# Attention phase: the probability-times-V matmuls run one period later, with six probability buffers, one normaliser buffer and re-timed unit follow-up work

A Trainium2 kernel in raw Bass for eight cores, reviewed for correctness before it was run.

## The reference

~~~python
import numpy as np
import jax
import jax.numpy as jnp
def _softmax(x, axis=-1):
    return jax.nn.softmax(x, axis=axis)
def _gelu(x):
    return jax.nn.gelu(x, approximate=True)
def _silu(x):
    return jax.nn.silu(x)
def _sigmoid(x):
    return jax.nn.sigmoid(x)
def _layernorm(x, axis=-1, eps=1e-5):
    m = jnp.mean(x, axis=axis, keepdims=True)
    v = jnp.var(x, axis=axis, keepdims=True)
    return (x - m) / jnp.sqrt(v + eps)
def _scatter_add(tgt, idx, src, axis=0):
    return tgt.at[idx].add(src)
def _segment_sum(src, seg, n):
    return jax.ops.segment_sum(src, seg, n)
kernel_name = 'mk_seq_postln_d1_jaxref_1024_255f34'
def setup_inputs(seed: int = 0):
    np.random.seed(seed)
    _w = jnp.asarray
    def _L0_attn_setup():
        import jax, jax.numpy as jnp
        import numpy as np
        D_MODEL = 1024
        N_HEADS = 16
        D_HEAD = D_MODEL // N_HEADS
        BLOCK = 128
        B, T = (2, 2048)
        def _flash_attention(Q, K, V, block_size, scale):
            Bb, H, Tt, d = Q.shape
            n_blocks = Tt // block_size
            Kb = K.reshape(Bb, H, n_blocks, block_size, d).transpose(2, 0, 1, 3, 4)
            Vb = V.reshape(Bb, H, n_blocks, block_size, d).transpose(2, 0, 1, 3, 4)
            starts = jnp.arange(n_blocks) * block_size
            q_pos = jnp.arange(Tt)
            def step(carry, xs):
                m, l, acc = carry
                kb, vb, st = xs
                scores = scale * jnp.einsum('bhtd,bhsd->bhts', Q, kb)
                kv_pos = st + jnp.arange(block_size)
                future = kv_pos[None, :] > q_pos[:, None]
                scores = jnp.where(future[None, None], -jnp.inf, scores)
                m_new = jnp.maximum(m, jnp.max(scores, axis=-1, keepdims=True))
                p = jnp.exp(scores - m_new)
                corr = jnp.exp(m - m_new)
                l = corr * l + jnp.sum(p, axis=-1, keepdims=True)
                acc = corr * acc + jnp.einsum('bhts,bhsd->bhtd', p, vb)
                return ((m_new, l, acc), None)
            m0 = jnp.full((Bb, H, Tt, 1), -jnp.inf, dtype=jnp.float32)
            l0 = jnp.zeros((Bb, H, Tt, 1), dtype=jnp.float32)
            a0 = jnp.zeros((Bb, H, Tt, d), dtype=jnp.float32)
            (m, l, acc), _ = jax.lax.scan(step, (m0, l0, a0), (Kb, Vb, starts))
            return acc / jnp.maximum(l, 1e-12)
        key = jax.random.key(seed)
        ks = jax.random.split(key, 5)
        x = jax.random.normal(ks[0], (B, T, D_MODEL), dtype=jnp.float32)
        def init_w(k):
            return jax.random.normal(k, (D_MODEL, D_MODEL), dtype=jnp.float32) / np.sqrt(D_MODEL).astype(np.float32)
        return {'x': x, 'Wq': init_w(ks[1]), 'Wk': init_w(ks[2]), 'Wv': init_w(ks[3]), 'Wo': init_w(ks[4])}
    _L0_attn_in = _L0_attn_setup()
    def _L0_ffn_setup():
        import jax, jax.numpy as jnp
        import numpy as np
        DIM = 1024
        HIDDEN = 3072
        SCALE = 1.0 / 127.0
        def _dequant(w_int, dtype):
            return w_int.astype(dtype) * jnp.asarray(SCALE, dtype)
        key = jax.random.key(seed)
        k_x, k_g, k_u, k_d = jax.random.split(key, 4)
        x = jax.random.normal(k_x, (4, 2048, DIM), dtype=jnp.float32)
        w_gate = jax.random.randint(k_g, (HIDDEN, DIM), -127, 128, dtype=jnp.int32)
        w_up = jax.random.randint(k_u, (HIDDEN, DIM), -127, 128, dtype=jnp.int32)
        w_down = jax.random.randint(k_d, (DIM, HIDDEN), -127, 128, dtype=jnp.int32)
        return {'x': x, 'w_gate': w_gate, 'w_up': w_up, 'w_down': w_down}
    _L0_ffn_in = _L0_ffn_setup()
    _d = {
        "L0_attn_x": _L0_attn_in["x"],
        "L0_attn_Wq": _L0_attn_in["Wq"],
        "L0_attn_Wk": _L0_attn_in["Wk"],
        "L0_attn_Wv": _L0_attn_in["Wv"],
        "L0_attn_Wo": _L0_attn_in["Wo"],
        "L0_ffn_w_gate": _L0_ffn_in["w_gate"],
        "L0_ffn_w_up": _L0_ffn_in["w_up"],
        "L0_ffn_w_down": _L0_ffn_in["w_down"],
    }
    _x0 = _d["L0_attn_x"]
    _d["L0_attn_x"] = jax.random.normal(jax.random.fold_in(jax.random.key(seed), 1), (4, 4096, 1024), dtype=_x0.dtype)
    del _x0
    return _d
def reference(L0_attn_x, L0_attn_Wq, L0_attn_Wk, L0_attn_Wv, L0_attn_Wo, L0_ffn_w_gate, L0_ffn_w_up, L0_ffn_w_down):
    def _L0_attn_ref(x, Wq, Wk, Wv, Wo):
        import jax, jax.numpy as jnp
        import numpy as np
        D_MODEL = 1024
        N_HEADS = 16
        D_HEAD = D_MODEL // N_HEADS
        BLOCK = 128
        B, T = (2, 2048)
        def _flash_attention(Q, K, V, block_size, scale):
            Bb, H, Tt, d = Q.shape
            n_blocks = Tt // block_size
            Kb = K.reshape(Bb, H, n_blocks, block_size, d).transpose(2, 0, 1, 3, 4)
            Vb = V.reshape(Bb, H, n_blocks, block_size, d).transpose(2, 0, 1, 3, 4)
            starts = jnp.arange(n_blocks) * block_size
            q_pos = jnp.arange(Tt)
            def step(carry, xs):
                m, l, acc = carry
                kb, vb, st = xs
                scores = scale * jnp.einsum('bhtd,bhsd->bhts', Q, kb)
                kv_pos = st + jnp.arange(block_size)
                future = kv_pos[None, :] > q_pos[:, None]
                scores = jnp.where(future[None, None], -jnp.inf, scores)
                m_new = jnp.maximum(m, jnp.max(scores, axis=-1, keepdims=True))
                p = jnp.exp(scores - m_new)
                corr = jnp.exp(m - m_new)
                l = corr * l + jnp.sum(p, axis=-1, keepdims=True)
                acc = corr * acc + jnp.einsum('bhts,bhsd->bhtd', p, vb)
                return ((m_new, l, acc), None)
            m0 = jnp.full((Bb, H, Tt, 1), -jnp.inf, dtype=jnp.float32)
            l0 = jnp.zeros((Bb, H, Tt, 1), dtype=jnp.float32)
            a0 = jnp.zeros((Bb, H, Tt, d), dtype=jnp.float32)
            (m, l, acc), _ = jax.lax.scan(step, (m0, l0, a0), (Kb, Vb, starts))
            return acc / jnp.maximum(l, 1e-12)
        Bx, Tx, _ = x.shape
        scale = 1.0 / np.sqrt(D_HEAD).astype(np.float32)
        def proj(W):
            y = jnp.einsum('btm,nm->btn', x, W)
            return y.reshape(Bx, Tx, N_HEADS, D_HEAD).transpose(0, 2, 1, 3)
        Q, K, V = (proj(Wq), proj(Wk), proj(Wv))
        O = _flash_attention(Q.astype(jnp.float32), K.astype(jnp.float32), V.astype(jnp.float32), BLOCK, scale)
        O = O.astype(x.dtype).transpose(0, 2, 1, 3).reshape(Bx, Tx, D_MODEL)
        return jnp.einsum('btm,nm->btn', O, Wo)
    def _L0_ffn_ref(x, w_gate, w_up, w_down):
        import jax, jax.numpy as jnp
        import numpy as np
        DIM = 1024
        HIDDEN = 3072
        SCALE = 1.0 / 127.0
        def _dequant(w_int, dtype):
            return w_int.astype(dtype) * jnp.asarray(SCALE, dtype)
        wg = _dequant(w_gate, x.dtype)
        wu = _dequant(w_up, x.dtype)
        wd = _dequant(w_down, x.dtype)
        gate = jnp.einsum('bsd,hd->bsh', x, wg)
        up = jnp.einsum('bsd,hd->bsh', x, wu)
        h = jax.nn.silu(gate) * up
        return jnp.einsum('bsh,dh->bsd', h, wd)
    x = L0_attn_x
    x = _layernorm(x + _L0_attn_ref(x, L0_attn_Wq, L0_attn_Wk, L0_attn_Wv, L0_attn_Wo), axis=-1)
    x = _layernorm(x + _L0_ffn_ref(x, L0_ffn_w_gate, L0_ffn_w_up, L0_ffn_w_down), axis=-1)
    return x
~~~

## The kernel before

This version passed the check below.

~~~python
import numpy as np
import ml_dtypes
from contextlib import ExitStack
import concourse.bass as bass
import concourse.mybir as mybir
from concourse.bass_utils import run_bass_kernel_spmd
F32 = mybir.dt.float32
BF16 = mybir.dt.bfloat16
I32 = mybir.dt.int32
AF = mybir.ActivationFunctionType
AX = mybir.AxisListType
ALU = mybir.AluOpType
SBUF_BASE = 16512
FULL_CFG = dict(D=1024, NH=16, DH=64, HID=3072, T=4096, B=4,
                SCALE=0.125, QSCALE=1.0 / 127.0, EPS=1e-5)
def _own_blocks(cfg, parity):
    return [2 * j + parity for j in range(cfg["T"] // 256)]
def _key_blocks(cfg, parity):
    out = []
    for g in range(cfg["T"] // 1024):
        out += [8 * g + 2 * j + parity for j in range(4)]
        out += [8 * g + 2 * j + 1 - parity for j in range(4)]
    return out
def preload_table_set(nc, set_name):
    from concourse.hw_specs import get_activation_tables
    names = list(get_activation_tables(nc.m.arch))
    idx = names.index(set_name)
    return nc.scalar.add_instruction(mybir.InstLoadActFuncSet(
        name=nc.get_next_instruction_name(), act_func_set_id=idx, ins=[], outs=[]))
class Sem:
    def __init__(self, stack, nc, name):
        self.h = stack.enter_context(nc.semaphore(name))
        self.n = 0
    def inc(self, instr, k=1):
        instr.then_inc(self.h, k)
        self.n += k
        return self.n
def wait(engine, sem, value):
    if value > 0:
        engine.wait_ge(sem.h, value)
def bank_steps(g):
    steps = []
    for kb in range(8 * g):
        steps.append(([(kb, 0, 512, 0)], None))
    own, oth = 8 * g, 8 * g + 4
    for base, m in ((own, 0), (oth, 1)):
        steps.append(([(base, 0, 512, 0)], (m, 1)))
    for base, m in ((own, 0), (oth, 1)):
        steps.append(([(base + 1, 128, 384, 0), (base + 3, 384, 128, 384)], (m, 384)))
    steps.append(([(own + 2, 256, 256, 0), (oth + 2, 256, 256, 256)], (2, 256)))
    return steps
def build_program(cfg):
    D, NH, HID, T = cfg["D"], cfg["NH"], cfg["HID"], cfg["T"]
    NCH = D // 128
    NHC = HID // 128
    TOWN = T // 2
    NTS = T // 512
    NBANK = TOWN // 512
    NPASS = NH // 2
    NTT = TOWN // 128
    NWB = 4
    NPT = 4
    NOS = 3
    QS = cfg["QSCALE"]
    VW = 4 * 65
    EPS = float(cfg["EPS"])
    nc = bass.Bass("TRN2", target_bir_lowering=False, num_devices=1)
    pe, dve, act, pool, sp_q = nc.tensor, nc.vector, nc.scalar, nc.gpsimd, nc.sync
    xP = nc.dram_tensor("xP", [NTS, 128, NCH * 512], F32, kind="ExternalInput").ap()
    xtok = nc.dram_tensor("xtok", [TOWN, D], F32, kind="ExternalInput").ap()
    wqP = nc.dram_tensor("wqP", [NPASS, 128, NCH * 128], F32, kind="ExternalInput").ap()
    wkP = nc.dram_tensor("wkP", [NPASS, 128, NCH * 128], F32, kind="ExternalInput").ap()
    wvP = nc.dram_tensor("wvP", [NPASS // 2, 128, NCH * 256], F32, kind="ExternalInput").ap()
    woP = nc.dram_tensor("woP", [128, NCH * D], F32, kind="ExternalInput").ap()
    wguP = nc.dram_tensor("wguP", [NHC, 128, 2 * D], I32, kind="ExternalInput").ap()
    wdP = nc.dram_tensor("wdP", [128, NHC * D], I32, kind="ExternalInput").ap()
    maskd = nc.dram_tensor("maskd", [128, 3 * 512], BF16, kind="ExternalInput").ap()
    identd = nc.dram_tensor("identd", [128, 128], BF16, kind="ExternalInput").ap()
    selfd = nc.dram_tensor("selfd", [128, 4], F32, kind="ExternalInput").ap()
    yout = nc.dram_tensor("yout", [TOWN, D], F32, kind="ExternalOutput").ap()
    linvd = nc.dram_tensor("linvd", [NPASS * NBANK, 1024], F32, kind="Internal").ap()
    wgub = nc.dram_tensor("wgub", [NHC, 128, 2 * D], BF16, kind="Internal").ap()
    wdb = nc.dram_tensor("wdb", [128, NHC * D], BF16, kind="Internal").ap()
    KB = 1024
    st = ExitStack()
    with st:
        def region(offset):
            at = [SBUF_BASE + offset]
            def place(name, shape, dtype):
                size = {F32: 4, BF16: 2}[dtype]
                for n in shape[1:]:
                    size *= n
                t = nc.alloc_sbuf_tensor_at(name, shape, dtype, offset=at[0])
                at[0] += (size + 31) // 32 * 32
                return t
            return place
        A0, B0, C0 = 0, 64 * KB, 112 * KB
        D0 = C0 + 58 * KB
        F0 = D0 + 28 * KB
        at_a = region(A0)
        xb = [at_a(f"xb{i}", [128, NCH * 512], BF16) for i in range(NTS)]
        at_a = region(A0)
        x1 = [at_a(f"x1_{t}", [128, D], F32) for t in range(NTT)]
        at_b = region(B0)
        ofm = at_b("ofm", [128, NCH * TOWN], BF16)
        wkb = [at_b(f"wkb{i}", [128, NCH * 128], BF16) for i in range(2)]
        wqb = [at_b(f"wqb{i}", [128, NCH * 128], BF16) for i in range(2)]
        wvb = [at_b(f"wvb{i}", [128, NCH * 256], BF16) for i in range(2)]
        at_b = region(B0 + 32 * KB)
        wob = at_b("wob", [128, NCH * D], BF16)
        at_b = region(B0)
        wd = at_b("wd", [128, NHC * D], BF16)
        at_c = region(C0)
        kbuf = [at_c(f"kbuf{i}", [128, T], BF16) for i in range(2)]
        qbuf = [at_c(f"qbuf{i}", [128, TOWN], BF16) for i in range(2)]
        vbuf = [at_c(f"vbuf{i}", [128, 32 * VW], BF16) for i in range(2)]
        at_c = region(C0)
        x1T = [at_c(f"x1T{i}", [128, NCH * 512], BF16) for i in range(4)]
        wgu = [at_c(f"wgu{i}", [128, 2 * D], BF16) for i in range(NWB)]
        ybf = [at_c(f"ybf{i}", [128, D], BF16) for i in range(3)]
        sgb = [at_c(f"sgb{i}", [128, 512], BF16) for i in range(2)]
        at_d = region(D0)
        pt = [at_d(f"pt{i}", [128, 1024], BF16) for i in range(NPT)]
        ostg = [at_d(f"ostg{i}", [65, 1024], F32) for i in range(NOS)]
        lb = [at_d(f"lb{i}", [64, 1024], F32) for i in range(2)]
        at_d = region(D0)
        hbuf = at_d("hbuf", [128, NHC * 512], BF16)
        at_f = region(F0)
        sq = at_f("sq", [128, 2048], BF16)
        mk = at_f("mk", [128, 3 * 512], BF16)
        ident = at_f("ident", [128, 128], BF16)
        onesb = at_f("onesb", [128, 32], BF16)
        onesf = at_f("onesf", [128, 128], F32)
        self4 = at_f("self4", [128, 4], F32)
        epsc = at_f("epsc", [128, 1], F32)
        cbias = [at_f(f"cbias{i}", [128, 1], F32) for i in range(2)]
        red = at_f("red", [128, 4], F32)
        e8 = at_f("e8", [128, 8], F32)
        kq = at_f("kq", [128, 4], F32)
        lcol = [at_f(f"lcol{i}", [128, 8], F32) for i in range(4)]
        rcol = [at_f(f"rcol{i}", [128, 8], F32) for i in range(4)]
        st6 = [at_f(f"st6_{i}", [128, 12], F32) for i in range(2)]
        mv = [at_f(f"mv{t}", [128, 8], F32) for t in range(NTT)]
        s_pe = Sem(st, nc, "s_pe")
        s_dve = Sem(st, nc, "s_dve")
        s_act = Sem(st, nc, "s_act")
        s_ini = Sem(st, nc, "s_ini")
        s_xb = [Sem(st, nc, f"s_xb{i}") for i in range(NTS)]
        s_wk = [Sem(st, nc, f"s_wk{i}") for i in range(2)]
        s_wq = [Sem(st, nc, f"s_wq{i}") for i in range(2)]
        s_wv = [Sem(st, nc, f"s_wv{i}") for i in range(2)]
        s_lc = [Sem(st, nc, f"s_lc{i}") for i in range(4)]
        s_lw = [Sem(st, nc, f"s_lw{i}") for i in range(4)]
        s_lb = [Sem(st, nc, f"s_lb{i}") for i in range(2)]
        s_wo = Sem(st, nc, "s_wo")
        s_x1 = [Sem(st, nc, f"s_x1{i}") for i in range(4)]
        s_wg = [Sem(st, nc, f"s_wg{i}") for i in range(NWB)]
        s_wd = [Sem(st, nc, f"s_wd{i}") for i in range(6)]
        s_out = Sem(st, nc, "s_out")
        s_cv = Sem(st, nc, "s_cv")
        s_ini.inc(sp_q.dma_start(mk[:, :], maskd), 16)
        s_ini.inc(sp_q.dma_start(ident[:, :], identd), 16)
        s_ini.inc(sp_q.dma_start(self4[:, :], selfd), 16)
        dve.memset(onesb[:, :], 1.0)
        dve.memset(onesf[:, :], 1.0)
        dve.memset(epsc[:, :], EPS)
        for i in range(2):
            ones_at = vbuf[i][:, :].rearrange("p (k c) -> p k c", c=65)[:, :, 64:65]
            s_dve.inc(dve.memset(ones_at, 1.0))
        preset = s_dve.n
        preload_table_set(nc, "natural_log_exp_and_others")
        wk_at, wq_at, wv_at = {}, {}, {}
        def load_wk(p):
            wk_at[p] = s_wk[p % 2].inc(pool.dma_start(wkb[p % 2][:, :], wkP[p]), 16)
        def load_wq(p):
            wq_at[p] = s_wq[p % 2].inc(pool.dma_start(wqb[p % 2][:, :], wqP[p]), 16)
        def load_wv(v):
            wv_at[v] = s_wv[v % 2].inc(pool.dma_start(wvb[v % 2][:, :], wvP[v]), 16)
        def load_x(ts):
            s_xb[ts].inc(pool.dma_start(xb[ts][:, :], xP[ts]), 16)
        load_wk(0)
        load_x(0)
        load_wq(0)
        load_wv(0)
        for ts in range(1, NTS):
            load_x(ts)
        load_wk(1)
        load_wq(1)
        load_wv(1)
        att_ps = ExitStack()
        sps = [att_ps.enter_context(nc.psum_tensor(f"sps{i}", [128, 1024], F32))
               for i in range(2)]
        ops = att_ps.enter_context(nc.psum_tensor("ops", [65, 1024], F32))
        pp = [att_ps.enter_context(nc.psum_tensor(f"pp{i}", [128, 512], F32))
              for i in range(2)]
        pp_free = [0, 0]
        pp_turn = [0]
        def next_pp():
            i = pp_turn[0] % 2
            pp_turn[0] += 1
            return i
        k_ready, q_ready, v_ready, c_ready = {}, {}, {}, {}
        def k_group(p, ts):
            i = next_pp()
            wait(pe, s_dve, pp_free[i])
            wait(pe, s_wk[p % 2], wk_at[p])
            wait(pe, s_xb[ts], 16)
            for c in range(NCH):
                mm = pe.matmul(pp[i][:, :], wkb[p % 2][:, c * 128:(c + 1) * 128],
                               xb[ts][:, c * 512:(c + 1) * 512],
                               start=(c == 0), stop=(c == NCH - 1))
                if c < NCH - 1:
                    yield 1.0
            s_pe.inc(mm)
            wait(dve, s_pe, s_pe.n)
            s_dve.inc(dve.tensor_copy(kbuf[p % 2][:, ts * 512:(ts + 1) * 512], pp[i][:, :]))
            pp_free[i] = s_dve.n
            k_ready[p] = s_dve.n
            yield 1.0
        def q_group(p, g):
            i = next_pp()
            wait(pe, s_dve, pp_free[i])
            wait(pe, s_wq[p % 2], wq_at[p])
            wait(pe, s_xb[2 * g], 16)
            for c in range(NCH):
                mm = pe.matmul(pp[i][:, :], wqb[p % 2][:, c * 128:(c + 1) * 128],
                               xb[2 * g][:, c * 512:(c + 1) * 512],
                               start=(c == 0), stop=(c == NCH - 1))
                if c < NCH - 1:
                    yield 1.0
            s_pe.inc(mm)
            wait(dve, s_pe, s_pe.n)
            s_dve.inc(dve.tensor_scalar_mul(qbuf[p % 2][:, g * 512:(g + 1) * 512],
                                            pp[i][:, :], cfg["SCALE"]))
            pp_free[i] = s_dve.n
            q_ready[p] = s_dve.n
            yield 1.0
        def v_group(v, ts, half):
            i = next_pp()
            wait(pe, s_dve, pp_free[i])
            wait(pe, s_wv[v % 2], wv_at[v])
            wait(pe, s_xb[ts], 16)
            for b in range(2):
                t0 = (2 * half + b) * 128
                for c in range(NCH):
                    mm = pe.matmul(pp[i][:, b * 256:(b + 1) * 256],
                                   xb[ts][:, c * 512 + t0:c * 512 + t0 + 128],
                                   wvb[v % 2][:, c * 256:(c + 1) * 256],
                                   start=(c == 0), stop=(c == NCH - 1))
                    if b == 0 or c < NCH - 1:
                        yield 0.52
            s_pe.inc(mm)
            wait(dve, s_pe, s_pe.n)
            kb = ts * 4 + half * 2
            dst = vbuf[v % 2][:, kb * VW:(kb + 2) * VW].rearrange(
                "p (k c) -> p k c", c=65)[:, :, 0:64]
            src = pp[i][:, :].rearrange("p (k c) -> p k c", c=64)
            s_dve.inc(dve.tensor_copy(dst, src))
            pp_free[i] = s_dve.n
            v_ready[v] = s_dve.n
            yield 0.52
        sq_free = [0]
        sq_at = [0, 0]
        nrm_at = [0, 0, 0]
        act_c = [0]
        e8_free = [0]
        def squares(p, part):
            src = (kbuf[p % 2][:, 0:2048], kbuf[p % 2][:, 2048:4096], qbuf[p % 2][:, :])[part]
            wait(dve, s_dve, max(k_ready[p], q_ready.get(p, 0)))
            wait(dve, s_pe, sq_free[0])
            for h in range(2):
                s_dve.inc(dve.tensor_mul(sq[:, h * 1024:(h + 1) * 1024],
                                         src[:, h * 1024:(h + 1) * 1024],
                                         src[:, h * 1024:(h + 1) * 1024]))
            sq_at[0] = s_dve.n
        def norms(p, part):
            i = next_pp()
            wait(pe, s_dve, max(pp_free[i], sq_at[0], preset))
            for j in range(4):
                mm = pe.matmul(pp[i][32 * j:32 * j + 32, :], onesb[:, :],
                               sq[:, j * 512:(j + 1) * 512], start=True, stop=True)
            s_pe.inc(mm)
            sq_free[0] = s_pe.n
            wait(dve, s_pe, s_pe.n)
            s_dve.inc(dve.reduce_max(red[:, part:part + 1], pp[i][:, :], axis=AX.X))
            pp_free[i] = s_dve.n
            nrm_at[part] = s_dve.n
        def spread(p):
            wait(dve, s_ini, s_ini.n)
            wait(dve, s_dve, s_dve.n)
            wait(dve, s_pe, e8_free[0])
            s_dve.inc(dve.tensor_max(red[:, 0:1], red[:, 0:1], red[:, 1:2]))
            wait(dve, s_dve, s_dve.n)
            dve.tensor_scalar_mul(e8[:, 0:4], self4[:, :], red[:, 0:1])
            s_dve.inc(dve.tensor_scalar_mul(e8[:, 4:8], self4[:, :], red[:, 2:3]))
            sq_at[1] = s_dve.n
        def gather_max(p):
            i = next_pp()
            wait(pe, s_dve, max(pp_free[i], sq_at[1]))
            e8_free[0] = s_pe.inc(pe.matmul(pp[i][:, 0:8], onesf[:, :], e8[:, :],
                                            start=True, stop=True))
            wait(dve, s_pe, s_pe.n)
            wait(dve, s_act, act_c[0])
            s_dve.inc(dve.reduce_max(kq[:, 0:2], pp[i][:, 0:8].rearrange(
                "p (a b) -> p a b", a=2), axis=AX.X))
            pp_free[i] = s_dve.n
            sq_at[1] = s_dve.n
        def roots(p):
            wait(act, s_dve, sq_at[1])
            s_act.inc(act.activation(kq[:, 2:4], kq[:, 0:2], AF.Ln))
            wait(act, s_act, s_act.n)
            act_c[0] = s_act.inc(act.activation(kq[:, 0:2], kq[:, 2:4], AF.Exp, scale=0.5))
            wait(dve, s_act, s_act.n)
            c_ready[p] = s_dve.inc(dve.scalar_tensor_tensor(
                cbias[p % 2][:, 0:1], kq[:, 0:1], -1.0, kq[:, 1:2],
                op0=ALU.mult, op1=ALU.mult))
        def bound(p):
            squares(p, 0)
            yield 0.5
            norms(p, 0)
            squares(p, 1)
            yield 1.5
            norms(p, 1)
            squares(p, 2)
            yield 1.5
            norms(p, 2)
            spread(p)
            yield 1.5
            gather_max(p)
            yield 0.5
            roots(p)
            yield 0.0
        def together(groups, stages):
            for g in groups:
                yield from g
                cost = next(stages, None)
                if cost is not None:
                    yield cost
            for cost in stages:
                yield cost
        def proj_kq(p):
            for ts in range(NTS):
                yield from k_group(p, ts)
                if ts % 2 == 1:
                    yield from q_group(p, ts // 2)
            if p + 2 < NPASS:
                wait(pool, s_pe, s_pe.n)
                load_wk(p + 2)
                load_wq(p + 2)
        def filler(p):
            if p + 1 >= NPASS:
                return
            v = (p + 2) // 2
            yield from proj_kq(p + 1)
            groups = []
            if 2 * v < NPASS:
                lo = 0 if p % 2 == 0 else NTS // 2
                groups = [v_group(v, ts, h) for ts in range(lo, lo + NTS // 2) for h in range(2)]
            yield from together(groups, bound(p + 1))
            if p % 2 == 1 and v + 1 < NPASS // 2:
                wait(pool, s_pe, s_pe.n)
                load_wv(v + 1)
        def filler_cost(p):
            if p + 1 >= NPASS:
                return 0.0
            cost = 12 * 8 + 5.5
            if 2 * ((p + 2) // 2) < NPASS:
                cost += 8 * 16 * 0.52
            return cost
        for ts in range(NTS):
            for _ in k_group(0, ts):
                pass
            if ts % 2 == 0:
                for _ in q_group(0, ts // 2):
                    pass
            if ts < NTS - 1:
                for h in range(2):
                    for _ in v_group(0, ts, h):
                        pass
            if ts == NTS // 2:
                squares(0, 0)
            if ts == NTS // 2 + 1:
                norms(0, 0)
        wait(pool, s_pe, s_pe.n)
        load_wk(2)
        load_wq(2)
        work = filler(0)
        rate = [filler_cost(0) / 68.0]
        credit = [0.0]
        def fill(least):
            if credit[0] < least:
                return
            while credit[0] > 0:
                cost = next(work, None)
                if cost is None:
                    credit[0] = 0.0
                    return
                credit[0] -= cost
        def ahead(units):
            for _ in range(units):
                next(work)
        squares(0, 1)
        for _ in v_group(0, NTS - 1, 0):
            pass
        norms(0, 1)
        squares(0, 2)
        for _ in v_group(0, NTS - 1, 1):
            pass
        norms(0, 2)
        spread(0)
        ahead(8)
        gather_max(0)
        ahead(4)
        roots(0)
        plan = []
        for p in range(NPASS):
            for g in range(NBANK):
                bs = bank_steps(g)
                for n, (segs, mask) in enumerate(bs):
                    plan.append(dict(p=p, g=g, unit=p * NBANK + g, segs=segs, mask=mask,
                                     first=(n == 0), last=(n == len(bs) - 1),
                                     opens=(g == 0 and n == 0)))
        exp_at = {}
        pt_at = {}
        pv_at = {}
        evac_at = [0]
        pending = []
        wo_ready = {}
        def scores(j):
            s = plan[j]
            p, g = s["p"], s["g"]
            buf = sps[j % 2]
            kt, qt = kbuf[p % 2], qbuf[p % 2]
            if j >= 2:
                wait(pe, s_act, exp_at[j - 2])
            if s["opens"]:
                wait(pe, s_dve, max(k_ready[p], q_ready[p]))
            for kb, q0, w, so in s["segs"]:
                for h in range(2):
                    r = slice(64 * h, 64 * h + 64)
                    mm = pe.matmul(buf[:, h * 512 + so:h * 512 + so + w],
                                   kt[r, kb * 128:kb * 128 + 128],
                                   qt[r, g * 512 + q0:g * 512 + q0 + w],
                                   start=True, stop=True)
            s_pe.inc(mm)
            wait(act, s_pe, s_pe.n)
            if s["opens"]:
                wait(act, s_dve, c_ready[p])
            exp_at[j] = s_act.inc(act.activation(pt[j % NPT][:, :], buf[:, :], AF.Exp,
                                                 bias=cbias[p % 2][:, 0:1]))
            pt_at[j] = (s_act, s_act.n)
        def masks(j):
            s = plan[j]
            if s["mask"] is None:
                return
            kind, stride = s["mask"]
            wait(dve, s_act, exp_at[j])
            if j == 0:
                wait(dve, s_ini, s_ini.n)
            t = pt[j % NPT][:, :]
            m = mk[:, kind * 512:(kind + 1) * 512]
            if stride == 1:
                tv = t.rearrange("p (h q) -> p h q", h=2)[:, :, 0:128]
                mv_ = m[:, 0:256].rearrange("p (h q) -> p h q", h=2)
            else:
                tv = t.rearrange("p (h b q) -> p h b q", h=2, q=128)[:, :, 0:4:stride // 128, :]
                mv_ = m.rearrange("p (h b q) -> p h b q", h=2, q=128)
            s_dve.inc(dve.tensor_mul(tv, tv, mv_))
            pt_at[j] = (s_dve, s_dve.n)
        def values(j, half_turn, turn_of_heads):
            s = plan[j]
            p = s["p"]
            vt = vbuf[(p // 2) % 2]
            if half_turn == 0:
                wait(pe, pt_at[j][0], pt_at[j][1])
                if s["first"]:
                    wait(pe, s_dve, evac_at[0])
                if s["opens"]:
                    wait(pe, s_dve, v_ready[p // 2])
            for kb, q0, w, so in s["segs"]:
                for half in range(2):
                    h = half ^ turn_of_heads
                    r = slice(64 * half, 64 * half + 64)
                    c0 = kb * VW + (2 * (p % 2) + h) * 65
                    mm = pe.matmul(ops[:, h * 512 + q0:h * 512 + q0 + w],
                                   vt[r, c0:c0 + 65],
                                   pt[j % NPT][r, h * 512 + so:h * 512 + so + w],
                                   start=(s["first"] and half_turn == 0),
                                   stop=(s["last"] and half_turn == 1),
                                   skip_group_check=True)
            pv_at[j] = s_pe.inc(mm)
        ostg_free = [0] * NOS
        lb_free = [0, 0]
        def unit_out(u, j):
            o = ostg[u % NOS]
            wait(dve, s_pe, pv_at[j])
            wait(dve, s_dve, ostg_free[u % NOS])
            evac_at[0] = s_dve.inc(dve.tensor_copy(o[:, :], ops[:, :]))
            i = u % 4
            wait(sp_q, s_dve, s_dve.n)
            s_lc[i].inc(sp_q.dma_start(lcol[i][:, :], o[64:65, :]), 16)
        def unit_recip(u):
            i = u % 4
            wait(dve, s_lc[i], s_lc[i].n)
            wait(dve, s_lw[i], s_lw[i].n)
            s_dve.inc(dve.reciprocal(rcol[i][:, :], lcol[i][:, :]))
            wait(sp_q, s_dve, s_dve.n)
            s_lw[i].inc(sp_q.dma_start(
                linvd[u:u + 1, :].rearrange("o (p f) -> (o p) f", f=8), rcol[i][:, :]), 16)
            wait(sp_q, s_lw[i], s_lw[i].n)
            k = u % 2
            wait(sp_q, s_dve, lb_free[k])
            s_lb[k].inc(sp_q.dma_start(
                lb[k][:, :], linvd[u:u + 1, :].partition_broadcast(64)), 16)
        def unit_scale(u):
            k = u % 2
            p, g = u // NBANK, u % NBANK
            o = ostg[u % NOS]
            wait(dve, s_lb[k], s_lb[k].n)
            for h in range(2):
                s_dve.inc(dve.tensor_mul(
                    ofm[64 * h:64 * h + 64, p * TOWN + g * 512:p * TOWN + g * 512 + 512],
                    o[0:64, h * 512:(h + 1) * 512], lb[k][:, h * 512:(h + 1) * 512]))
            ostg_free[u % NOS] = s_dve.n
            lb_free[k] = s_dve.n
            wo_ready[u] = s_dve.n
        def settle(now):
            while pending and pending[0][0] <= now:
                pending.pop(0)[1]()
        pieces = [(wgub[n], wguP[n]) for n in range(NHC)]
        pieces += [(wdb[:, n * 2 * D:(n + 1) * 2 * D], wdP[:, n * 2 * D:(n + 1) * 2 * D])
                   for n in range(NHC // 2)]
        def convert_piece():
            if pieces:
                to, of = pieces.pop(0)
                wait(pool, s_pe, s_pe.n)
                s_cv.inc(pool.dma_start(to, of), 16)
        def wo_load(n):
            s_wo.inc(pool.dma_start(wob[:, n * 2 * D:(n + 1) * 2 * D],
                                    woP[:, n * 2 * D:(n + 1) * 2 * D]), 16)
        def x1_load(t):
            s_x1[t // 4].inc(pool.dma_start(x1[t][:, :], xtok[t * 128:(t + 1) * 128, :]), 16)
        def look_ahead(j):
            nonlocal work
            if j >= NJ:
                return
            s = plan[j]
            if s["opens"] and j > 0:
                for _ in work:
                    pass
                p = s["p"]
                work = filler(p)
                rate[0] = filler_cost(p) / 67.0
                credit[0] = 0.0
            scores(j)
        def finished(j):
            done = plan[j]
            if done["last"]:
                u = done["unit"]
                unit_out(u, j)
                pending.append((j + 6, lambda u=u: unit_recip(u)))
                pending.append((j + 16, lambda u=u: unit_scale(u)))
                pending.sort(key=lambda e: e[0])
            if done["p"] < NPASS - 1:
                if j % 13 == 12:
                    convert_piece()
            else:
                n = j - (NJ - 68)
                if n < 8 and n % 2 == 0:
                    wait(pool, s_pe, s_pe.n)
                    wo_load(n // 2)
                elif n >= 8 and n % 3 == 0 and n // 3 - 3 < NTT:
                    wait(pool, s_pe, s_pe.n)
                    x1_load(n // 3 - 3)
        NJ = len(plan)
        periods = []
        for j in range(NJ):
            if periods and len(periods[-1]) == 1 and plan[periods[-1][0]]["unit"] == plan[j]["unit"]:
                periods[-1].append(j)
            else:
                periods.append([j])
        periods.append([])
        AT_END = 7.5
        scores(0)
        scores(1)
        before = []
        for n, now in enumerate(periods):
            heads = n % 2
            if before:
                wait(pe, s_pe, pv_at[before[-1]])
            for j in before:
                values(j, 1, heads)
                finished(j)
            if now and plan[now[0]]["first"]:
                steps = len(bank_steps(plan[now[0]]["g"]))
                share = max(0.0, rate[0] * steps - AT_END) / ((steps + 1) // 2)
            for j in now:
                look_ahead(j + 2)
                masks(j)
                if plan[j]["first"] and j > 0:
                    credit[0] += AT_END
                    fill(0.1)
                values(j, 0, heads)
                settle(j)
            credit[0] += share
            fill(1.0)
            before = now
        att_pe = s_pe.n
        att_act = s_act.n
        att_dve = s_dve.n
        att_ps.close()
        dps = [[st.enter_context(nc.psum_tensor(f"dps{i}_{h}", [128, 512], F32))
                for h in range(2)] for i in range(2)]
        ups = [st.enter_context(nc.psum_tensor(f"ups{i}", [128, 512], F32)) for i in range(2)]
        gps = st.enter_context(nc.psum_tensor("gps", [128, 512], F32))
        tps = st.enter_context(nc.psum_tensor("tps", [128, 1024], BF16))
        dps_free = [[(s_act, att_act)] * 2, [(s_act, att_act)] * 2]
        tps_free = [(s_dve, att_dve)]
        ybf_free = [att_pe] * 3
        ybf_at = {}
        x1T_at = {}
        def moments(t, h, ready):
            xv = x1[t][:, h * 512:(h + 1) * 512]
            wait(dve, s_dve, ready)
            s_dve.inc(dve.bn_stats(st6[t % 2][:, 6 * h:6 * h + 6], xv))
        def mean_var(t):
            m = mv[t]
            wait(dve, s_dve, s_dve.n)
            s_dve.inc(dve.bn_aggr(m[:, 0:2], st6[t % 2][:, :]))
            wait(dve, s_dve, s_dve.n)
            return s_dve.inc(dve.tensor_scalar_mul(m[:, 4:5], m[:, 0:1], -1.0))
        def rstd_shift(t, ready):
            m = mv[t]
            wait(act, s_dve, ready)
            s_act.inc(act.activation(m[:, 5:6], m[:, 1:2], AF.Ln, bias=epsc[:, 0:1]))
            wait(act, s_act, s_act.n)
            s_act.inc(act.activation(m[:, 2:3], m[:, 5:6], AF.Exp, scale=-0.5))
            wait(act, s_act, s_act.n)
            s_act.inc(act.activation(m[:, 3:4], m[:, 4:5], AF.Identity, scale=m[:, 2:3]))
            wait(act, s_act, s_act.n)
        def out_proj(t):
            g, i = t // 4, t % 2
            if t % 4 == 0:
                wait(pe, s_dve, max(wo_ready[p * NBANK + g] for p in range(NPASS)))
                if t == 0:
                    wait(pe, s_wo, s_wo.n)
            for h in range(2):
                wait(pe, dps_free[i][h][0], dps_free[i][h][1])
                for kc in range(NCH):
                    mm = pe.matmul(dps[i][h][:, :],
                                   ofm[:, kc * TOWN + t * 128:kc * TOWN + t * 128 + 128],
                                   wob[:, kc * D + h * 512:kc * D + h * 512 + 512],
                                   start=(kc == 0), stop=(kc == NCH - 1))
                s_pe.inc(mm)
                wait(dve, s_pe, s_pe.n)
                if h == 0:
                    wait(dve, s_x1[t // 4], s_x1[t // 4].n)
                xv = x1[t][:, h * 512:(h + 1) * 512]
                s_dve.inc(dve.tensor_add(xv, dps[i][h][:, :], xv))
                dps_free[i][h] = (s_dve, s_dve.n)
                moments(t, h, s_dve.n)
            ready = mean_var(t)
            rstd_shift(t, ready)
            wait(act, s_pe, ybf_free[t % 3])
            ybf_at[t] = s_act.inc(act.activation(ybf[t % 3][:, :], x1[t][:, :], AF.Identity,
                                                 bias=mv[t][:, 3:4], scale=mv[t][:, 2:3]))
        def turn(t):
            g, k = t // 4, t % 4
            wait(pe, s_act, ybf_at[t])
            wait(pe, tps_free[0][0], tps_free[0][1])
            for c in range(NCH):
                mm = pe.transpose(tps[:, c * 128:(c + 1) * 128],
                                  ybf[t % 3][:, c * 128:(c + 1) * 128], ident[:, :])
            ybf_free[t % 3] = s_pe.inc(mm)
            wait(act, s_pe, s_pe.n)
            dst = x1T[g][:, :].rearrange("p (c q) -> p c q", c=NCH)[:, :, k * 128:(k + 1) * 128]
            src = tps[:, :].rearrange("p (c q) -> p c q", c=NCH)
            x1T_at[g] = s_act.inc(act.copy(dst, src))
            tps_free[0] = (s_act, s_act.n)
        wgu_free = [att_pe] * NWB
        wgu_at = {}
        wgu_next = [0]
        def load_wgu():
            n = wgu_next[0]
            if n >= NBANK * NHC:
                return
            i = n % NWB
            wait(pool, s_pe, wgu_free[i])
            wgu_at[n] = s_wg[i].inc(pool.dma_start(wgu[i][:, :], wgub[n % NHC]), 16)
            wgu_next[0] += 1
        wd_next = [0]
        def load_wd():
            n = wd_next[0]
            if n < 6:
                s_wd[n].inc(pool.dma_start(wd[:, n * 4 * D:(n + 1) * 4 * D],
                                           wdb[:, n * 4 * D:(n + 1) * 4 * D]), 16)
                wd_next[0] += 1
        wait(pool, s_cv, s_cv.n)
        for _ in range(NWB):
            load_wgu()
        LAG = 2
        for t in range(NTT + LAG):
            if t == 2:
                settle(NJ + 100)
                ofm_done = s_dve.n
            if t >= LAG:
                turn(t - LAG)
            if t < NTT:
                out_proj(t)
            if t == NTT - 1:
                wait(pool, s_pe, s_pe.n)
        gps_free = [0]
        ups_free = [0, 0]
        sgb_free = [0, 0]
        h_at = {}
        h_free = [0]
        def gate_up(g):
            xt = x1T[g]
            wait(pe, s_act, x1T_at[g])
            for hc in range(NHC):
                n = g * NHC + hc
                i = n % NWB
                j = hc % 2
                wait(pe, s_wg[i], wgu_at[n])
                wait(pe, s_act, gps_free[0])
                if n == 0:
                    wait(pe, s_dve, max(pp_free))
                for c in range(NCH):
                    mm = pe.matmul(gps[:, :], wgu[i][:, c * 128:(c + 1) * 128],
                                   xt[:, c * 512:(c + 1) * 512],
                                   start=(c == 0), stop=(c == NCH - 1))
                g_done = s_pe.inc(mm)
                wait(pe, s_dve, ups_free[j])
                for c in range(NCH):
                    mm = pe.matmul(ups[j][:, :], wgu[i][:, D + c * 128:D + (c + 1) * 128],
                                   xt[:, c * 512:(c + 1) * 512],
                                   start=(c == 0), stop=(c == NCH - 1))
                wgu_free[i] = s_pe.inc(mm)
                wait(act, s_pe, g_done)
                wait(act, s_dve, sgb_free[j])
                gps_free[0] = s_act.inc(act.activation(sgb[j][:, :], gps[:, :], AF.Silu, scale=QS))
                wait(dve, s_pe, max(wgu_free[i], h_free[0]))
                wait(dve, s_act, s_act.n)
                h_at[hc] = s_dve.inc(dve.scalar_tensor_tensor(
                    hbuf[:, hc * 512:(hc + 1) * 512], ups[j][:, :], QS * QS, sgb[j][:, :],
                    op0=ALU.mult, op1=ALU.mult))
                ups_free[j] = s_dve.n
                sgb_free[j] = s_dve.n
                load_wgu()
                if hc % 2 == 0:
                    load_wd()
        ln2_ready = {}
        def finish_tile(t):
            rstd_shift(t, ln2_ready[t])
            if t == NTT - 1:
                both = s_act.n
                s_act.inc(act.activation(x1[t][:, 0:512], x1[t][:, 0:512], AF.Identity,
                                         bias=mv[t][:, 3:4], scale=mv[t][:, 2:3]))
                wait(sp_q, s_act, s_act.n)
                s_out.inc(sp_q.dma_start(yout[t * 128:(t + 1) * 128, 0:512],
                                         x1[t][:, 0:512]), 16)
                wait(dve, s_act, both)
                s_dve.inc(dve.tensor_scalar(x1[t][:, 512:D], x1[t][:, 512:D], mv[t][:, 2:3],
                                            mv[t][:, 3:4], ALU.mult, ALU.add))
                wait(sp_q, s_dve, s_dve.n)
                s_out.inc(sp_q.dma_start(yout[t * 128:(t + 1) * 128, 512:D],
                                         x1[t][:, 512:D]), 16)
                return
            s_act.inc(act.activation(x1[t][:, :], x1[t][:, :], AF.Identity,
                                     bias=mv[t][:, 3:4], scale=mv[t][:, 2:3]))
            wait(sp_q, s_act, s_act.n)
            s_out.inc(sp_q.dma_start(yout[t * 128:(t + 1) * 128, :], x1[t][:, :]), 16)
        def down(g):
            preload_table_set(nc, "natural_log_exp_and_others")
            for k in range(4):
                t = 4 * g + k
                i = t % 2
                for h in range(2):
                    wait(pe, dps_free[i][h][0], dps_free[i][h][1])
                    for hc in range(NHC):
                        if k == 0 and h == 0:
                            wait(pe, s_dve, h_at[hc])
                            if g == 0 and hc % 4 == 0:
                                wait(pe, s_wd[hc // 4], 16)
                        mm = pe.matmul(dps[i][h][:, :],
                                       hbuf[:, hc * 512 + k * 128:hc * 512 + k * 128 + 128],
                                       wd[:, hc * D + h * 512:hc * D + h * 512 + 512],
                                       start=(hc == 0), stop=(hc == NHC - 1))
                    s_pe.inc(mm)
                    wait(dve, s_pe, s_pe.n)
                    xv = x1[t][:, h * 512:(h + 1) * 512]
                    wait(dve, s_act, ybf_at[t])
                    s_dve.inc(dve.scalar_tensor_tensor(xv, xv, mv[t][:, 2:3], dps[i][h][:, :],
                                                       op0=ALU.mult, op1=ALU.add))
                    dps_free[i][h] = (s_dve, s_dve.n)
                    moments(t, h, s_dve.n)
                ln2_ready[t] = mean_var(t)
                if g > 0:
                    finish_tile(t - 4)
                if g == NBANK - 1:
                    finish_tile(t)
            h_free[0] = s_pe.n
        for g in range(NBANK):
            preload_table_set(nc, "silu_and_others")
            gate_up(g)
            down(g)
        wait(sp_q, s_out, s_out.n)
    return nc
def make_core_inputs(cfg, x, wq, wk, wv, wo, wg, wu, wd):
    bf = ml_dtypes.bfloat16
    tril = np.triu(np.ones((128, 128), np.float32))
    D, HID, T = cfg["D"], cfg["HID"], cfg["T"]
    nch, nhc, npass = D // 128, HID // 128, cfg["NH"] // 2
    def rows_by_chunk(w, cols):
        n = w.shape[0] // cols
        return np.ascontiguousarray(
            w.T.reshape(nch, 128, n, cols).transpose(2, 1, 0, 3)).reshape(n, 128, nch * cols)
    wqP = rows_by_chunk(wq, 128)
    wkP = rows_by_chunk(wk, 128)
    wvP = rows_by_chunk(wv, 256)
    woP = np.ascontiguousarray(
        wo.T.reshape(nch, 128, D).transpose(1, 0, 2)).reshape(128, nch * D)
    wguP = np.ascontiguousarray(np.concatenate(
        [rows_by_chunk(wg, 128), rows_by_chunk(wu, 128)], axis=2))
    wdP = np.ascontiguousarray(
        wd.T.reshape(nhc, 128, D).transpose(1, 0, 2)).reshape(128, nhc * D)
    identv = np.eye(128, dtype=np.float32).astype(bf)
    selfv = np.zeros((128, 4), np.float32)
    for s in range(4):
        selfv[32 * s, s] = 1.0
    in_maps = []
    for c in range(2 * cfg["B"]):
        b, H = c // 2, c % 2
        cols = np.concatenate([np.arange(g * 128, (g + 1) * 128) for g in _own_blocks(cfg, H)])
        keys = np.concatenate([np.arange(g * 128, (g + 1) * 128) for g in _key_blocks(cfg, H)])
        xk = x[b][keys]
        xP = np.ascontiguousarray(
            xk.reshape(T // 512, 512, nch, 128).transpose(0, 3, 2, 1)).reshape(
                T // 512, 128, nch * 512)
        other = np.full((128, 128), float(H), np.float32)
        maskv = np.concatenate([tril] * 4 + [other] * 4 + [tril, other] * 2, axis=1).astype(bf)
        in_maps.append(dict(
            xP=xP, xtok=np.ascontiguousarray(x[b][cols]), wqP=wqP, wkP=wkP, wvP=wvP,
            woP=woP, wguP=wguP, wdP=wdP, maskd=maskv, identd=identv, selfd=selfv))
    return in_maps
def assemble_output(cfg, results):
    T, D, B = cfg["T"], cfg["D"], cfg["B"]
    out = np.empty((B, T, D), np.float32)
    for c, r in enumerate(results):
        b, H = c // 2, c % 2
        cols = np.concatenate([np.arange(g * 128, (g + 1) * 128) for g in _own_blocks(cfg, H)])
        out[b, cols, :] = np.asarray(r["yout"])
    return out
def kernel(L0_attn_x, L0_attn_Wq, L0_attn_Wk, L0_attn_Wv, L0_attn_Wo,
           L0_ffn_w_gate, L0_ffn_w_up, L0_ffn_w_down):
    cfg = FULL_CFG
    x = np.ascontiguousarray(np.asarray(L0_attn_x, dtype=np.float32))
    in_maps = make_core_inputs(
        cfg, x,
        np.asarray(L0_attn_Wq, np.float32), np.asarray(L0_attn_Wk, np.float32),
        np.asarray(L0_attn_Wv, np.float32), np.asarray(L0_attn_Wo, np.float32),
        np.asarray(L0_ffn_w_gate, np.int32), np.asarray(L0_ffn_w_up, np.int32),
        np.asarray(L0_ffn_w_down, np.int32))
    nc = build_program(cfg)
    res = run_bass_kernel_spmd(nc, in_maps, core_ids=list(range(2 * cfg["B"])))
    return assemble_output(cfg, res.results)
~~~

## The change

The change lets the tensor engine run further behind the exponentials. A step's first half-turn of value matmuls is issued one period after its mask, and the second half-turn one period after that, so the tensor engine should seldom wait on ScalarE or VectorE. Six `pt` buffers carry the longer lifetime; the space comes from reducing `lb` to one buffer. The reciprocal and scaling of each finished unit are re-timed against the current step (`tick`) so that one `lb` is enough, and projection filler is placed in front of the first value matmuls of a new bank.

~~~diff
--- before.py
+++ after.py
@@ -58,9 +58,9 @@
     NBANK = TOWN // 512
     NPASS = NH // 2
     NTT = TOWN // 128
     NWB = 4
-    NPT = 4
+    NPT = 6
     NOS = 3
     QS = cfg["QSCALE"]
     VW = 4 * 65
     EPS = float(cfg["EPS"])
@@ -121,9 +121,9 @@
         sgb = [at_c(f"sgb{i}", [128, 512], BF16) for i in range(2)]
         at_d = region(D0)
         pt = [at_d(f"pt{i}", [128, 1024], BF16) for i in range(NPT)]
         ostg = [at_d(f"ostg{i}", [65, 1024], F32) for i in range(NOS)]
-        lb = [at_d(f"lb{i}", [64, 1024], F32) for i in range(2)]
+        lb = [at_d("lb0", [64, 1024], F32)]
         at_d = region(D0)
         hbuf = at_d("hbuf", [128, NHC * 512], BF16)
         at_f = region(F0)
         sq = at_f("sq", [128, 2048], BF16)
@@ -150,9 +150,9 @@
         s_wq = [Sem(st, nc, f"s_wq{i}") for i in range(2)]
         s_wv = [Sem(st, nc, f"s_wv{i}") for i in range(2)]
         s_lc = [Sem(st, nc, f"s_lc{i}") for i in range(4)]
         s_lw = [Sem(st, nc, f"s_lw{i}") for i in range(4)]
-        s_lb = [Sem(st, nc, f"s_lb{i}") for i in range(2)]
+        s_lb = [Sem(st, nc, "s_lb0")]
         s_wo = Sem(st, nc, "s_wo")
         s_x1 = [Sem(st, nc, f"s_x1{i}") for i in range(4)]
         s_wg = [Sem(st, nc, f"s_wg{i}") for i in range(NWB)]
         s_wd = [Sem(st, nc, f"s_wd{i}") for i in range(6)]
@@ -489,9 +489,9 @@
                                    stop=(s["last"] and half_turn == 1),
                                    skip_group_check=True)
             pv_at[j] = s_pe.inc(mm)
         ostg_free = [0] * NOS
-        lb_free = [0, 0]
+        lb_free = [0]
         def unit_out(u, j):
             o = ostg[u % NOS]
             wait(dve, s_pe, pv_at[j])
             wait(dve, s_dve, ostg_free[u % NOS])
@@ -507,14 +507,14 @@
             wait(sp_q, s_dve, s_dve.n)
             s_lw[i].inc(sp_q.dma_start(
                 linvd[u:u + 1, :].rearrange("o (p f) -> (o p) f", f=8), rcol[i][:, :]), 16)
             wait(sp_q, s_lw[i], s_lw[i].n)
-            k = u % 2
+            k = 0
             wait(sp_q, s_dve, lb_free[k])
             s_lb[k].inc(sp_q.dma_start(
                 lb[k][:, :], linvd[u:u + 1, :].partition_broadcast(64)), 16)
         def unit_scale(u):
-            k = u % 2
+            k = 0
             p, g = u // NBANK, u % NBANK
             o = ostg[u % NOS]
             wait(dve, s_lb[k], s_lb[k].n)
             for h in range(2):
@@ -557,10 +557,11 @@
             done = plan[j]
             if done["last"]:
                 u = done["unit"]
                 unit_out(u, j)
-                pending.append((j + 6, lambda u=u: unit_recip(u)))
-                pending.append((j + 16, lambda u=u: unit_scale(u)))
+                late = (6, 13) if done["g"] == NBANK - 1 else (8, 18)
+                pending.append((tick[0] + late[0], lambda u=u: unit_recip(u)))
+                pending.append((tick[0] + late[1], lambda u=u: unit_scale(u)))
                 pending.sort(key=lambda e: e[0])
             if done["p"] < NPASS - 1:
                 if j % 13 == 12:
                     convert_piece()
@@ -578,34 +579,41 @@
             if periods and len(periods[-1]) == 1 and plan[periods[-1][0]]["unit"] == plan[j]["unit"]:
                 periods[-1].append(j)
             else:
                 periods.append([j])
-        periods.append([])
+        periods += [[], []]
         AT_END = 7.5
         scores(0)
         scores(1)
-        before = []
+        begun, fresh = [], []
+        tick = [0]
         for n, now in enumerate(periods):
             heads = n % 2
-            if before:
-                wait(pe, s_pe, pv_at[before[-1]])
-            for j in before:
+            tick[0] = now[0] if now else NJ
+            if begun:
+                wait(pe, s_pe, pv_at[begun[-1]])
+            for j in begun:
                 values(j, 1, heads)
                 finished(j)
             if now and plan[now[0]]["first"]:
                 steps = len(bank_steps(plan[now[0]]["g"]))
                 share = max(0.0, rate[0] * steps - AT_END) / ((steps + 1) // 2)
+            new_bank = bool(fresh) and plan[fresh[0]]["first"] and fresh[0] > 0
+            if not new_bank:
+                for j in fresh:
+                    values(j, 0, heads)
             for j in now:
                 look_ahead(j + 2)
                 masks(j)
-                if plan[j]["first"] and j > 0:
-                    credit[0] += AT_END
-                    fill(0.1)
-                values(j, 0, heads)
                 settle(j)
+            if new_bank:
+                credit[0] += AT_END
             credit[0] += share
             fill(1.0)
-            before = now
+            if new_bank:
+                for j in fresh:
+                    values(j, 0, heads)
+            begun, fresh = fresh, now
         att_pe = s_pe.n
         att_act = s_act.n
         att_dve = s_dve.n
         att_ps.close()
~~~

## The check

The check is the build for the chip, then a run in the instruction-level simulator with its race detector on. The run must end, and the outputs must be finite and agree with the reference within bounds. The ways it can end:

A. it passes
B. a data race: two accesses to the same memory (SBUF, PSUM or DRAM) that nothing orders, a PSUM bank conflict among them
C. a semaphore race: a wait that different increments can meet, or an increment or clear that is not ordered with a wait and can change what the wait sees
D. deadlock or hang: instructions wait on each other for ever, whether the build finds the cycle, the simulator stops, or the run times out
E. NaN or inf turns up in an output or on the way
F. wrong values: finite, but they differ from the reference by more than the check allows
G. a read of memory that was never written or still holds another tile's data, or an access out of bounds
H. the build refuses the kernel: no space, an operand or instruction that the hardware rules do not allow, or a check of the builder such as low-precision accumulation
I. the chip stops the program with an error

## The review, before the run

**SBUF space.** `pt` takes 6 × 2 KB, `ostg` 3 × 4 KB and `lb` 4 KB, which is exactly the 28 KB between `D0` and `F0`. `hbuf` (24 KB) overlays `pt` and `ostg`. Its first write waits on `wgu_free`, behind PE work that waited on `wo_ready[31]`. Safe.

**`pt` reuse.** ACT writes `pt[j % NPT]` in `scores(j)`, called as `look_ahead(j + 2)`, so slot `(j+2)%6` last held step j-4.
- Both halves of `values(j-4)` must be issued on PE before that score matmul, whose semaphore the exp waits for.
- With `now=[a,a+1]`, `begun` is at worst `[a-4,a-3]`, and its second half-turn opens the period.
- Periods of one step (units have 5, 13, 21 or 29 steps) only make this looser.
- The first trips agree: `scores(6)` follows `values(0,1)`, `scores(8)` follows `values(2,1)`, `scores(10)` follows `values(4,1)`.
- Masks reach PE through `wait(pe, pt_at[j][0], pt_at[j][1])`.

**`ops` accumulation and row tiles.** Within a period, `begun` (half 1) and `fresh` (half 0) use the same `heads`, so each row tile keeps to one bank.
- The next period flips the pairing after `wait(pe, s_pe, pv_at[begun[-1]])`.
- The last value matmul of the previous period is the first half-turn of this same `begun[-1]`, so the wait covers everything before it.
- The two half-turns of a step get opposite parities, so all four key-half and head pairs are covered.

**Bank change.** If a unit ends in period k, its second half-turn and `unit_out` come at the start of period k+2. The next unit's first half-turn comes later in that period and waits on the fresh `evac_at[0]`. Old and new units never mix in `ops`. A first step always begins its own period, so `new_bank` sees it.

**Tail.** The two empty periods give the last step both half-turns. `att_pe`, `att_act` and `att_dve` are read after them. Reuse of the `ops` banks by `ups` is behind PE's wait for `wo_ready[31]`.

**Single `lb`: the place that deserves the least trust.** `unit_recip(u+1)` must be traced after `unit_scale(u)`. Otherwise `lb_free[0]` is stale and the DMA overwrites live data. Let L be the last step of unit u; its `tick` is L+3.
- g=3 then g=0: scale at L+16. The next unit's tick is L+8, so its reciprocal is also at L+16. This is a tie. The scale was appended earlier and `pending.sort(key=lambda e: e[0])` is stable, so the scale runs first.
- g=0 then g=1: scale at L+21, reciprocal at L+24.
- g=1 then g=2: L+21 against L+32.
- g=2 then g=3: L+21 against L+38.
- Last unit: both entries run in order in `settle(NJ + 100)`, and unit 30's scale was due at NJ-9.

The DMA waits on `lb_free[k]`, and the scale waits on `s_lb[k].n`. Only one transfer is in flight on `s_lb`, so no other increment can meet that wait.

**`ostg`, `lcol`, `rcol`.** Three consecutive units span at least 39 steps, against a scale delay of at most 18, so `ostg_free` is current. The four `lcol`/`rcol` pairs are protected as before.

**`vbuf`, `kbuf`, `qbuf`.** Old-pass values now run up to three periods after the next pass's filler is installed. That filler issues 96 units of K and Q work before any V group, at roughly 4 to 12 units per period. Each V copy also waits on the current `s_pe.n`. K and Q are not read by the values; they are read by scores, which keep their place, and by `squares`.

**Late loads.** `wo_load` and `x1_load` run only for finished steps of pass 7, when the projections are drained, and each waits on `s_pe.n`. The 36 conversion slots match the 36 pieces.

**Deadlock.** Every wait names a count already produced in trace order, and queues are in order, so no cycle can form. `tick` exists before `finished` is first called.

**Numerics.** Only instruction order changes; the summation order in `ops` keeps its structure.

Chances: A 93%, B 3%, C 0.5%, D 0.5%, E 0.5%, F 1.5%, G 0.5%, H 0.4%, I 0.1%.

Forecast: A

## The result

The version passed the check.

## An earlier try

An earlier version of this change produced NaN or inf:

~~~text
NonfiniteError: st6_0_126 has 512 nonfinite elements, 33.33333333333333%
~~~

From that version to this one:

~~~diff
--- before.py
+++ after.py
@@ -558,8 +558,9 @@
             if done["last"]:
                 u = done["unit"]
                 unit_out(u, j)
-                pending.append((j + 9, lambda u=u: unit_recip(u)))
-                pending.append((j + 22, lambda u=u: unit_scale(u)))
+                late = (6, 13) if done["g"] == NBANK - 1 else (8, 18)
+                pending.append((tick[0] + late[0], lambda u=u: unit_recip(u)))
+                pending.append((tick[0] + late[1], lambda u=u: unit_scale(u)))
                 pending.sort(key=lambda e: e[0])
             if done["p"] < NPASS - 1:
                 if j % 13 == 12:
@@ -584,8 +585,10 @@
         scores(0)
         scores(1)
         begun, fresh = [], []
+        tick = [0]
         for n, now in enumerate(periods):
             heads = n % 2
+            tick[0] = now[0] if now else NJ
             if begun:
                 wait(pe, s_pe, pv_at[begun[-1]])
             for j in begun:
~~~

## Which parts matter

Each of these was run through the same check:

- the change without its part at lines 62 to 62 (from `NPT = 4`) of the kernel before: failed with a data race ("RaceCondition: Single-core race (core 0) / READ(pt0_95) without proper synchronization with prior op WRITE(pt0_95) which is Activation instruction #7, but this READ is only synchronized with Activation instructions through #6. / Prior Instruction I-770 : ACT Activation out=[dt.bfloat16@pt0_95_set:[[1024, 128], [1, 1024]]] in=[dt.float32@sps0_set:[[1024, 128], [1, 1024]], dt.float32@cbias0_111_set:[[1, 128], [1, 1]], 1, 0] func=ActivationFunctionType.Exp  update:S[s_act]++1")
- the change without its part at lines 125 to 154 (from `lb = [at_d(f"lb{i}", [64, 1024], F32) for i in range(2)]`) of the kernel before: passed the check

## Why

**The six `pt` buffers.** `look_ahead(j + 2)` lets the exponential of step j+2 write `pt[(j + 2) % NPT]`. That slot is free only once both half-turns of `values` for its old step stand earlier on the tensor queue.

Count the first trips. Trip 0 has now=[0,1] and calls `scores(2)` and `scores(3)`. Trip 1 has now=[2,3], issues the first half-turns of steps 0 and 1, then calls `scores(4)` and `scores(5)`. Trip 2 opens with the second half-turns of steps 0 and 1, and only then calls `scores(6)`. When trip 1 ends, steps 0 to 5 are all live, so six slots are exactly enough.

The run with `NPT = 4` shows that four are too few. There step 4 writes pt0 in trip 1 while step 0 still owes its second half-turn in trip 2. No wait of the tensor engine before that read covers step 4's exponential, and that exponential waits only for `scores(4)`, which stands ahead of the read, so nothing holds that read in order.

The counts fit the message. `roots(0)` makes two activations, so the exponential of step 4 is number 7. The tensor engine's last wait on ScalarE before the read is for step 3, number 6, in `scores(5)`. By the same count, five slots would let step 5 overwrite pt0 (not run).

**One `lb`.** `unit_scale(u)` must be traced before `unit_recip(u+1)`. Otherwise `wait(sp_q, s_dve, lb_free[k])` holds an old count, and the scale can read the next unit's normaliser. The tight pair is a g=3 unit followed by the five-step g=0 unit of the next pass.

With L the last step of the g=3 unit, `tick[0]` is L+3 when it finishes. Its scale is due at L+16. The next unit finishes at tick L+8, so its reciprocal is due at L+16 too. The scale was appended first and Python's sort is stable, so the scale runs first. One step more delay on that scale would reverse the pair (not run).

The earlier version used `j + 9` and `j + 22`. Its scale was due at L+22 and the next reciprocal at L+14, which is the reversed order. That version failed with nonfinite elements, and the two edits printed, the delays and `tick`, cured it.

The evidence does not settle the path to NaN. By the code the reversed order swaps one finite reciprocal for another, and how that becomes nonfinite is not shown. The two edits were also not run apart.

**The part at lines 125 to 154.** Leaving it out restores the second `lb` allocation and the second `s_lb`, while `k = 0` stays. The second buffer is then never used, so the pass says nothing for or against alternation. By size, `lb1` would start at `F0` and lie on `sq`, since 12 + 12 + 8 KB exceeds the 28 KB region. Two buffers in use with `NPT = 6` would overwrite `sq` (not run).

**`ops`.** A unit ending in period k gets its second half-turn and its copy to `ostg` at the top of period k+2. The next unit's first value matmuls come later in that trip and wait for `evac_at[0]`, set moments before. Issuing `fresh` ahead of `begun` there would restart the bank before it was emptied (not run).

At the end, `periods += [[], []]` gives the last step both half-turns. With one empty period its second half-turn and `unit_out` would be missing (not run).

## On a chip

No chip run is shown. The page "PSUM — Partial Sum Buffer" of the Trainium skill reports that writes from different row tiles into one bank and quadrant at the same time raise an error or give silently wrong sums. The value matmuls use two row tiles on the `ops` banks, and by the code `wait(pe, s_pe, pv_at[begun[-1]])` and the shared `heads` keep them apart; whether the simulator would notice a slip there is not shown.

## The review in hindsight

The forecast was right. Two counts decided it: the trip order "`scores(6)` follows `values(0,1)`, `scores(8)` follows `values(2,1)`", whose failing counterpart the `NPT = 4` run shows, and the tie at L+16 on the single `lb`. The review named `lb` as the place of least trust, and the failed earlier try changed exactly that timing.

It has small flaws. It gives the scale delay as "at most 18", but that is measured from `tick`; from the unit's last step it reaches 21, still well under 39. It puts filler at "roughly 4 to 12 units per period"; at the start of an early pass the later share at g=0 is (2.5 × 5 − 7.5) / 3, about 1.7. The lower figure only makes the `vbuf` argument safer.

It also found the 28 KB exactly full but did not add that `region` checks nothing, so a tile past the end would land on `sq` silently.

## What to carry to other kernels

When a consumer is moved one period later, count the live steps at the fullest point of the trace and compare them with the number of buffers; here six were needed and four gave a data race. When a buffer is cut to one, list the due times of its release and of the next fill for every pair of neighbouring work items, ties included. A wait that copies a counter at trace time covers only the releases already traced. A part-removed run that leaves a buffer unused is no proof about sharing it.
